# A change to a kernel

A Trainium2 kernel in raw Bass. Each change is traced through the code before it is run; then its result is given, and at the end why.

## The inputs

From the reference program:

~~~python
kernel_name = 'mk_flamingo_gated_d1_seqx_r8_158b79'
~~~

The reference program's inputs, by name, type and shape:

~~~text
x: float32 [4, 256, 256]
ctx_512: float32 [4, 256, 64]
g_xattn: float32 [1]
g_ffn: float32 [1]
L0_xattn_W_k: float32 [64, 64]
L0_xattn_b_k: float32 [64]
L0_xattn_ln_gamma: float32 [256]
L0_xattn_ln_beta: float32 [256]
L0_ffn_gate_weight: float32 [16, 256]
L0_ffn_e_score_correction_bias: float32 [16]
L0_ffn_gate_w: float32 [16, 128, 256]
L0_ffn_up_w: float32 [16, 128, 256]
L0_ffn_down_w: float32 [16, 256, 128]
L0_ffn_sh_gate_w: float32 [256, 256]
L0_ffn_sh_up_w: float32 [256, 256]
L0_ffn_sh_down_w: float32 [256, 256]
~~~

## The kernel

This version passes the check below. Parts that the changes do not touch are left out, as marked.

~~~python
from contextlib import ExitStack
import concourse.bass as bass
from concourse import mybir
F32 = mybir.dt.float32
F32R = mybir.dt.float32r
ALU = mybir.AluOpType
ACT = mybir.ActivationFunctionType
AX = mybir.AxisListType
P = 128
B, S, D = 4, 256, 256
CD = 64
E, FE = 16, 128
FS = 256
GROUPS, TOPK_GROUPS, TOPK = 4, 2, 4
ROUTED_SCALE = 2.5
NT = B * S // P
HALF = 4
HTOK = HALF * P
C = D // P
NSH = FS // P
NF = NSH + E
WCOL = 2 * C * P + D
GU = 2 * C * P
SIM_SCALE = float(D) ** -0.5
LN_EPS, SIM_EPS = 1e-5, 1e-6
PEN = float(2.0 ** 127)
OUT_OF_GROUP = -PEN / 2
WEIGHTED_LAST = (NSH, NSH + 1)
SPLIT_ON_VECTOR = (5, 13)
V_GAMMA, V_BETA, V_BIAS, V_GATES = 0, S, 2 * S, 2 * S + E
VROW = 2 * S + E + 2
def build(nc, x, ctxw, vecs, route_w, w_packed, out):
    x_v = x.rearrange("(t p) d -> p t d", p=P)
    out_v = out.rearrange("(t p) d -> p t d", p=P)
    w_v = w_packed.rearrange("n p c -> p n c")
    weight_rows = nc.dram_tensor("weight_rows", (2 * E, HTOK), F32, kind="Internal").ap()
    with ExitStack() as ctx:
        def sb(name, shape, dt=F32):
            return ctx.enter_context(nc.sbuf_tensor(name, shape, dt))
        def sem(name):
            return ctx.enter_context(nc.semaphore(name))
        bank = [ctx.enter_context(nc.psum_tensor(f"bank{i}", [P, 512], F32)) for i in range(8)]
        gate_ps, up_ps = bank[0:2], bank[2:4]
        acc_ps = [bank[4:6], bank[6:8]]
        kv_ps, kvT_ps = bank[4], bank[5]
        lnT_ps = [bank[0], bank[1], bank[6], bank[7]]
        qT_ps = [bank[2], bank[3], bank[6], bank[7]]
        sim_ps = [bank[0], bank[1], bank[6], bank[7]]
        hT_ps = [bank[2], bank[3], bank[6], bank[7]]
        logitT_ps, logit_ps = [bank[4], bank[6]], [bank[5], bank[7]]
        fin_ps = [bank[4:6], bank[0:2]]
        ident = sb("ident", [P, P])
        fold = sb("fold", [2 * E, E])
        before = sb("before", [P, GROUPS, GROUPS])
        zeros = sb("zeros", [P, HTOK], F32R)
        half_neg = sb("half_neg", [P, 2])
        vec = sb("vec", [P, VROW])
        gamma, beta = vec[:, V_GAMMA:V_GAMMA + S], vec[:, V_BETA:V_BETA + S]
        gates = sb("gates", [P, 2])
        cw = sb("cw", [CD + 1, B * S + CD])
# ... lines 61 to 63 left out
        kvT = sb("kvT", [CD, B * S])
        xs = sb("xs", [P, NT, D])
        ln = sb("ln", [P, NT, D])
# ... lines 67 to 71 left out
        x1 = sb("x1", [P, NT, D])
        hid = sb("hid", [P, NT, D])
# ... lines 74 to 103 left out
        w_hi, w_lo = sb("w_hi", [P, 2, WCOL], F32R), sb("w_lo", [P, 2, WCOL], F32R)
# ... lines 105 to 107 left out
        act_f = sb("act_f", [P, 2, HTOK])
        act_hi, act_lo = sb("act_hi", [P, 2, HTOK], F32R), sb("act_lo", [P, 2, HTOK], F32R)
        ffnT = sb("ffnT", [P, 2, C, HTOK])
# ... lines 111 to 117 left out
        kv_done, kvT_done = sem("kv_done"), sem("kvT_done")
        kv_ready, kvT_ready = sem("kv_ready"), sem("kvT_ready")
        dve_order = sem("dve_order")
        var_ready, rstd_ready = sem("var_ready"), sem("rstd_ready")
        def per_batch(name):
            return [sem(f"{name}{b}") for b in range(B)]
        ln_ready, lnT_done, lnT_ready = per_batch("ln_ready"), per_batch("lnT_done"), per_batch("lnT_ready")
# ... lines 125 to 127 left out
        hid_ready, hT_done = per_batch("hid_ready"), per_batch("hT_done")
        hThi_ready, hTlo_ready = per_batch("hThi_ready"), per_batch("hTlo_ready")
# ... lines 130 to 133 left out
        lo_gu, lo_d = sem("lo_gu"), sem("lo_d")
        gate_done, up_done, down_done = sem("gate_done"), sem("up_done"), sem("down_done")
        silu_done, weighted_done = sem("silu_done"), sem("weighted_done")
        act_done, acthi_done, actlo_done = sem("act_done"), sem("acthi_done"), sem("actlo_done")
        ffn0_ready, ffn1_ready = sem("ffn0_ready"), sem("ffn1_ready")
        fin_done, res_ready = sem("fin_done"), sem("res_ready")
        block = ctx.enter_context(nc.Block())
        def tiles(b):
            return (2 * b, 2 * b + 1)
        def each_step(eng, step, between):
            def straight(first, last):
                for k in range(first, last):
                    step(k, k % 2, k)
                    for piece in between.get(k, ()):
                        piece()
            def loop(first, last):
                with eng.Fori(first // 2, last // 2) as j:
                    for s in range(2):
                        step(2 * j + s, s, first)
            straight(0, NF + 2)
            loop(NF + 2, 2 * NF - 2)
            straight(2 * NF - 2, 2 * NF)
        @block.sync
        def _(sp):
            def load_slice(n, par):
                sp.dma_start(w_raw[:, bass.ds(n, 1), :], w_v[:, bass.ds(n, 1), :]).then_inc(w_in[par], 16)
            def load_row(row, par):
                sp.dma_start(w_row[:, par, :], weight_rows[bass.ds(row, 1), :].partition_broadcast(P)
                             .rearrange("p o t -> p (o t)")).then_inc(row_in[par], 16)
            def write_rows(h):
                sp.wait_ge(blk_ready, h + 1)
                rows = weight_rows[h * E:(h + 1) * E, :].rearrange("(c n) (t q k) -> c q (n t) k", c=2, q=4, k=32)
                for c in range(2):
                    sp.dma_start(rows[c], w_blk[:, h, 32 * c:32 * c + 32]).then_inc(rows_out, 16)
                sp.wait_ge(rows_out, 32 * (h + 1))
            for b in range(B):
                sp.dma_start(xs[:, 2 * b:2 * b + 2, :], x_v[:, 2 * b:2 * b + 2, :]).then_inc(x_in[b], 16)
            ahead = 8
            for n in range(ahead):
                if n >= 2:
                    sp.wait_ge(w_in[n % 2], 16 * (n // 2))
                load_slice(n, n % 2)
            write_rows(0)
            load_row(0, 0)
            load_row(1, 1)
            with sp.Fori(ahead // 2, NF // 2) as j:
                for s in range(2):
                    sp.wait_ge(w_in[s], 16 * j)
                    load_slice(2 * j + s, s)
                    sp.wait_ge(act_done, 2 * j + (s + 1 - ahead + NSH))
                    load_row(2 * j + (s + 2 - ahead), s)
            with sp.Fori(NF // 2, NF // 2 + (ahead - 4) // 2) as j:
                for s in range(2):
                    sp.wait_ge(act_done, 2 * j + (s + 1 - ahead + NSH))
                    load_row(2 * j + (s + 2 - ahead), s)
            write_rows(1)
            with sp.Fori(E // 2, E) as j:
                for s in range(2):
                    sp.wait_ge(act_done, 2 * j + (s - 1 + 2 * NSH))
                    load_row(2 * j + s, s)
            for b in range(B):
                sp.wait_ge(res_ready, b + 1)
                sp.dma_start(out_v[:, 2 * b:2 * b + 2, :], x1[:, 2 * b:2 * b + 2, :]).then_inc(out_done, 16)
            sp.wait_ge(out_done, 16 * B)
        @block.gpsimd
        def _(pool):
# ... lines 200 to 211 left out
            def root(layer, b):
                roots[0] += 1
                pool.wait_ge(var_ready, roots[0])
                t = slice(2 * b, 2 * b + 2)
                nc.gpsimd.tensor_tensor(rstd[:, layer, t], var_eps[:, layer, t], half_neg[:], ALU.pow)\
                  .then_inc(rstd_ready, 1)
            def low(k, n, par, cols, high, done):
                pool.wait_ge(high, k + 1)
                nc.gpsimd.tensor_tensor(w_lo[:, par, cols], w_raw[:, bass.ds(n, 1), cols].rearrange("p o c -> p (o c)"),
                                        w_hi[:, par, cols].bitcast(F32), ALU.subtract).then_inc(done, 1)
            def low_gu(k, n, par):
                low(k, n, par, slice(0, GU), hi_gu, lo_gu)
            def low_d(k, n, par):
                low(k, n, par, slice(GU, WCOL), hi_d, lo_d)
            def step(k, par, first):
                base = 0 if first + 2 < NF else NF
                if first + 2 < 2 * NF:
                    low_gu(k + 2, k + (2 - base), par)
                base = 0 if first + 1 < NF else NF
                if first + 1 < 2 * NF:
                    low_d(k + 1, k + (1 - base), 1 - par)
            for b in range(B):
                root(0, b)
            pool.wait_ge(gwhi_ready, 1)
            nc.gpsimd.tensor_tensor(gw_parts[:, :, E:2 * E], gw[:], gw_parts[:, :, 0:E].bitcast(F32), ALU.subtract)\
              .then_inc(gwlo_ready, 1)
            root(1, 0)
            root(1, 1)
            low_gu(0, 0, 0)
            low_d(0, 0, 0)
            root(2, 0)
            root(2, 1)
            low_gu(1, 1, 1)
            root(1, 2)
            each_step(pool, step, {1: [lambda: root(1, 3)], 6: [lambda: root(2, 2)], 8: [lambda: root(2, 3)]})
        @block.scalar
        def _(act):
            act.dma_start(cw[:], ctxw).then_inc(ctxw_in, 16)
            act.dma_start(vec[:], vecs.partition_broadcast(P).rearrange("p o v -> p (o v)")).then_inc(vec_in, 16)
            act.dma_start(gw[:], route_w.rearrange("(c p) e -> p c e", p=P)).then_inc(gw_in, 16)
            def high(n, par, cols, done):
                nc.scalar.copy(w_hi[:, par, cols], w_raw[:, bass.ds(n, 1), cols].rearrange("p o c -> p (o c)"))\
                  .then_inc(done, 1)
            def high_gu(k, n, par, landed, free=True):
                if landed is not None:
                    act.wait_ge(w_in[par], landed)
                if free:
                    act.wait_ge(up_done, k - 1)
                high(n, par, slice(0, GU), hi_gu)
            def high_d(k, n, par, free=True):
                if free:
                    act.wait_ge(down_done, k - 1)
                high(n, par, slice(GU, WCOL), hi_d)
            def kvT_copy(h):
                act.wait_ge(kvT_done, h + 1)
                nc.scalar.copy(kvT[:, h * HTOK:(h + 1) * HTOK], kvT_ps[0:CD, :]).then_inc(kvT_ready, 1)
            def kv_copy(h):
                act.wait_ge(kv_done, h + 1)
                nc.scalar.copy(kv[:, HALF * h:HALF * h + HALF, :].rearrange("p t d -> p (t d)"),
                               kv_ps[:, 0:HALF * CD]).then_inc(kv_ready, 1)
            def ln_copy(b):
                act.wait_ge(lnT_done[b], 1)
                nc.scalar.copy(lnT[:, b, :, :].rearrange("p c t -> p (c t)"), lnT_ps[b][:, :])\
                  .then_inc(lnT_ready[b], 1)
            def q_copy(b):
                act.wait_ge(qT_done[b], 1)
                nc.scalar.copy(qT[:, b, :], qT_ps[b][0:CD, 0:S]).then_inc(qT_ready[b], 1)
            def softmax_exp(b):
                act.wait_ge(max_ready[b], 1)
                for t in tiles(b):
                    nc.scalar.activation(prob[:, t, :], logit[:, t, :], ACT.Exp, bias=neg_max[:, t:t + 1],
                                         accum_out=exp_sum[:, t:t + 1]).then_inc(exp_ready[b], 1)
            def hidden_high(b):
                act.wait_ge(hT_done[b], 1)
                nc.scalar.copy(hT_hi[:, b // 2, :, b % 2 * S:(b % 2 + 1) * S],
                               hT_ps[b][:, :].rearrange("p (c t) -> p c t", c=C)).then_inc(hThi_ready[b], 1)
            def logitT_copy(h):
                act.wait_ge(logitT_done, h + 1)
                nc.scalar.copy(logitT[:, h, :], logitT_ps[h][0:2 * E, :]).then_inc(logitT_ready, 1)
            def logit_exp(h):
                act.wait_ge(logit_done, h + 1)
                nc.scalar.activation(inv_score[:, h, :, :], logit_ps[h][:, 0:HALF * E].rearrange("p (t e) -> p t e", e=E),
                                     ACT.Exp, scale=-1.0).then_inc(score_ready, 1)
            def step(k, par, first):
                split_here = k not in SPLIT_ON_VECTOR if first < NF else True
                act.wait_ge(gate_done, k + 1)
                if first >= 2:
                    act.wait_ge(act_done, k - 1)
                nc.scalar.activation(silu_g[:, par, :], gate_ps[par][:, :], ACT.Silu).then_inc(silu_done, 1)
                base = 0 if first + 2 < NF else NF
                if first + 2 < 2 * NF:
                    high_gu(k + 2, k + (2 - base), par, None if base else 8 * (k + (2 - par)) + 16)
                if split_here:
                    act.wait_ge(act_done, k + 1)
                    if first >= 2:
                        act.wait_ge(down_done, k - 1)
                    nc.scalar.copy(act_hi[:, par, :], act_f[:, par, :]).then_inc(acthi_done, 1)
                else:
                    table_change[k]()
                base = 0 if first + 1 < NF else NF
                if first + 1 < 2 * NF:
                    high_d(k + 1, k + (1 - base), 1 - par, first >= 1)
            def ffn_copy(h):
                act.wait_ge(down_done, NF * (h + 1))
                nc.scalar.copy(ffnT[:, h, 0, :], acc_ps[h][0][:, :]).then_inc(ffn0_ready, 1)
            table_change = {5: lambda: (softmax_exp(2), softmax_exp(3)), 13: lambda: logit_exp(1)}
            act.wait_ge(vec_in, 16)
            nc.scalar.activation(gates[:], vec[:, V_GATES:V_GATES + 2], ACT.Tanh).then_inc(gates_ready, 1)
            act.wait_ge(gw_in, 16)
            nc.scalar.copy(gw_parts[:, :, 0:E], gw[:]).then_inc(gwhi_ready, 1)
            kv_copy(0)
            kvT_copy(0)
            ln_copy(0)
            ln_copy(1)
            q_copy(0)
            q_copy(1)
            kv_copy(1)
            kvT_copy(1)
            high_gu(0, 0, 0, 16, False)
            ln_copy(2)
            ln_copy(3)
            q_copy(2)
            q_copy(3)
            softmax_exp(0)
            high_d(0, 0, 0, False)
            high_gu(1, 1, 1, 16, False)
            softmax_exp(1)
            hidden_high(0)
            hidden_high(1)
            logitT_copy(0)
            logit_exp(0)
            each_step(act, step, {
                10: [lambda: hidden_high(2)],
                11: [lambda: hidden_high(3)],
                12: [lambda: logitT_copy(1)],
                NF: [lambda: ffn_copy(0)],
            })
            ffn_copy(1)
        @block.vector
        def _(dve):
            order = [0]
            def link(ins):
                order[0] += 1
                ins.then_inc(dve_order, 1)
                dve.wait_ge(dve_order, order[0])
            def mean_var(layer, b, source, scale2, eps):
                for t in tiles(b):
# ... lines 359 to 364 left out
                nc.vector.tensor_scalar(var_eps[:, layer, ts], meanvar[:, layer, ts, 1], scale2, eps,
                                        ALU.mult, ALU.add).then_inc(var_ready, 1)
            def normalise(layer, b, n_root, source, dst, ready):
                dve.wait_ge(rstd_ready, n_root)
                for t in tiles(b):
                    nc.vector.tensor_scalar(dst[:, t, :], source[:, t, :], meanvar[:, layer, t, 0:1],
                                            rstd[:, layer, t:t + 1], ALU.subtract, ALU.mult).then_inc(ready[b], 1)
            def x_stats(b):
                dve.wait_ge(x_in[b], 16)
                mean_var(0, b, lambda t: xs[:, t, :], 1.0, LN_EPS)
            def sim_of(b, t):
                return sim_ps[b][:, (t % 2) * S:(t % 2 + 1) * S]
            def sim_stats(b):
                dve.wait_ge(sim_done[b], 1)
                mean_var(1, b, lambda t: sim_of(b, t), SIM_SCALE ** 2, SIM_EPS)
            def sim_centre(b):
                for t in tiles(b):
                    nc.vector.scalar_tensor_tensor(centred[:, t, :], sim_of(b, t), meanvar[:, 1, t, 0:1], gamma,
                                                   ALU.subtract, ALU.mult).then_inc(sim_read[b], 1)
            def sim_logits(b, n_root):
                ts = slice(2 * b, 2 * b + 2)
                dve.wait_ge(rstd_ready, n_root)
                link(nc.vector.tensor_scalar(sim_rstd[:, ts], rstd[:, 1, ts], SIM_SCALE, None, ALU.mult))
                dve.wait_ge(sim_read[b], 2)
                for t in tiles(b):
                    ins = nc.vector.scalar_tensor_tensor(logit[:, t, :], centred[:, t, :], sim_rstd[:, t:t + 1],
                                                         beta, ALU.mult, ALU.add)
                link(ins)
                nc.vector.tensor_reduce(neg_max[:, ts], logit[:, ts, :], AX.X, ALU.max, negate=True)\
                  .then_inc(max_ready[b], 1)
            def residual(b):
                ts = slice(2 * b, 2 * b + 2)
                dve.wait_ge(exp_ready[b], 2)
                link(nc.vector.reciprocal(exp_rec[:, ts], exp_sum[:, ts]))
                link(nc.vector.tensor_scalar(attn_scale[:, ts], exp_rec[:, ts], gates[:, 0:1], None, ALU.mult))
                for t in tiles(b):
                    ins = nc.vector.scalar_tensor_tensor(x1[:, t, :], prob[:, t, :], attn_scale[:, t:t + 1],
                                                         xs[:, t, :], ALU.mult, ALU.add)
                link(ins)
            def x1_stats(b):
                mean_var(2, b, lambda t: x1[:, t, :], 1.0, LN_EPS)
            def hidden_low(b):
                dve.wait_ge(hThi_ready[b], 1)
                cols = slice(b % 2 * S, (b % 2 + 1) * S)
                nc.vector.tensor_tensor(hT_lo[:, b // 2, :, cols], hT_ps[b][:, :].rearrange("p (c t) -> p c t", c=C),
                                        hT_hi[:, b // 2, :, cols].bitcast(F32), ALU.subtract)\
                  .then_inc(hTlo_ready[b], 1)
            def step(k, par, first):
                dve.wait_ge(silu_done, k + 1)
                gated = silu_g
                late = first in WEIGHTED_LAST
                if not late and not (first < NSH or NF <= first < NF + NSH):
                    routed = k + (1 - NSH if first < NF else 1 - 2 * NSH)
                    dve.wait_ge(row_in[par], 8 * (routed + (1 - par)))
                    nc.vector.tensor_tensor(weighted[:, par, :], silu_g[:, par, :], w_row[:, par, :], ALU.mult)\
                      .then_inc(weighted_done, 1)
                    dve.wait_ge(weighted_done, routed - len(WEIGHTED_LAST))
                    gated = weighted
                dve.wait_ge(up_done, k + 1)
                if first >= 2:
                    dve.wait_ge(actlo_done, k - 1)
                ins = nc.vector.tensor_tensor(act_f[:, par, :], up_ps[par][:, :], gated[:, par, :], ALU.mult)
                if late:
                    link(ins)
                    dve.wait_ge(row_in[par], 16)
                    ins = nc.vector.tensor_tensor(act_f[:, par, :], act_f[:, par, :], w_row[:, par, :], ALU.mult)
                ins.then_inc(act_done, 1)
                if first >= 2:
                    dve.wait_ge(down_done, k - 1)
                if first < NF and k in SPLIT_ON_VECTOR:
                    dve.wait_ge(act_done, k + 1)
                    nc.vector.tensor_copy(act_hi[:, par, :], act_f[:, par, :]).then_inc(acthi_done, 1)
                dve.wait_ge(acthi_done, k + 1)
                nc.vector.tensor_tensor(act_lo[:, par, :], act_f[:, par, :], act_hi[:, par, :].bitcast(F32),
                                        ALU.subtract).then_inc(actlo_done, 1)
            member = choice[:].rearrange("p t (g m) -> p (t g) m", g=GROUPS)
            def rank_groups(h):
                def grid(a):
                    return a.rearrange("p t (g h) -> p t g h", g=GROUPS)
                dve.wait_ge(score_ready, h + 1)
                bias = vec[:, V_BIAS:V_BIAS + E].unsqueeze(1).to_broadcast([P, HALF, E])
                link(nc.vector.tensor_scalar(inv_score[:, h], inv_score[:, h], 1.0, None, ALU.add))
                link(nc.vector.reciprocal(score[:, HALF * h:HALF * h + HALF, :], inv_score[:, h]))
                link(nc.vector.tensor_tensor(choice[:], score[:, HALF * h:HALF * h + HALF, :], bias, ALU.add))
                nc.vector.tensor_tensor(pairs[:, :, 0:3], member[:, :, 0:3], member[:, :, 1:4], ALU.add)
                nc.vector.tensor_tensor(pairs[:, :, 3:5], member[:, :, 0:2], member[:, :, 2:4], ALU.add)
                link(nc.vector.tensor_tensor(pairs[:, :, 5:6], member[:, :, 0:1], member[:, :, 3:4], ALU.add))
                link(nc.vector.tensor_reduce(gscore[:].rearrange("p t g -> p (t g)"), pairs[:], AX.X, ALU.max))
                other = gscore[:].unsqueeze(2).to_broadcast([P, HALF, GROUPS, GROUPS])
                own = gscore[:].unsqueeze(3).to_broadcast([P, HALF, GROUPS, GROUPS])
                nc.vector.tensor_tensor(grid(beats[:]), other, own, ALU.is_gt)
                link(nc.vector.tensor_tensor(grid(ties[:]), other, own, ALU.is_equal))
                earlier = before[:].rearrange("p g h -> p (g h)").unsqueeze(1).to_broadcast([P, HALF, GROUPS * GROUPS])
                link(nc.vector.tensor_tensor(ties[:], ties[:], earlier, ALU.mult))
                link(nc.vector.tensor_tensor(beats[:], beats[:], ties[:], ALU.add))
                link(nc.vector.tensor_reduce(rank[:], beats[:].rearrange("p t (g h) -> p (t g) h", g=GROUPS),
                                             AX.X, ALU.add))
            def mask_groups():
                link(nc.vector.scalar_tensor_tensor(masked[:].rearrange("p t (g m) -> p (t g) m", g=GROUPS),
                                                    rank[:].unsqueeze(2).to_broadcast([P, HALF * GROUPS, E // GROUPS]),
# ... lines 465 to 471 left out
                link(ins)
            def pick_experts(h):
                link(nc.vector.tensor_tensor(picked[:], masked[:], replaced[:], ALU.not_equal))
                link(nc.vector.tensor_tensor(pick_w[:], picked[:], score[:, HALF * h:HALF * h + HALF, :], ALU.mult))
                link(nc.vector.tensor_reduce(w_sum[:], pick_w[:], AX.X, ALU.add))
                link(nc.vector.tensor_scalar(w_sum[:], w_sum[:], 1.0 / ROUTED_SCALE, 1e-20 / ROUTED_SCALE,
                                             ALU.mult, ALU.add))
                link(nc.vector.reciprocal(w_rec[:], w_sum[:]))
                link(nc.vector.tensor_tensor(w_tok[:, h, :, :].rearrange("p e t -> p t e"), pick_w[:],
                                             w_rec[:].unsqueeze(2).to_broadcast([P, HALF, E]), ALU.mult))
                nc.vector.transpose(w_blk[:, h, :], w_tok[:, h, :, :].rearrange("p e t -> p (e t)"))\
                  .then_inc(blk_ready, 1)
            def ffn_copy(h):
                dve.wait_ge(down_done, NF * (h + 1))
                nc.vector.tensor_copy(ffnT[:, h, 1, :], acc_ps[h][1][:, :]).then_inc(ffn1_ready, 1)
            def result(h):
                for b in range(2):
                    t = HALF * h + 2 * b
                    dve.wait_ge(fin_done, 2 * h + b + 1)
                    nc.vector.scalar_tensor_tensor(x1[:, t:t + 2, :].rearrange("p t d -> p (t d)"),
                                                   fin_ps[h][b][:, :], gates[:, 1:2],
                                                   x1[:, t:t + 2, :].rearrange("p t d -> p (t d)"),
                                                   ALU.mult, ALU.add).then_inc(res_ready, 1)
            nc.vector.memset(zeros[:].bitcast(F32), 0.0).then_inc(zeros_ready, 1)
            x_stats(0)
            x_stats(1)
            normalise(0, 0, 1, xs, ln, ln_ready)
            normalise(0, 1, 2, xs, ln, ln_ready)
            dve.wait_ge(ident_ready, 2)
            nc.vector.tensor_tensor(fold[:], ident[0:2 * E, 0:E], ident[0:2 * E, E:2 * E], ALU.add)\
              .then_inc(ident_ready, 1)
            x_stats(2)
            x_stats(3)
            normalise(0, 2, 3, xs, ln, ln_ready)
            normalise(0, 3, 4, xs, ln, ln_ready)
            dve.wait_ge(vec_in, 16)
            sim_stats(0)
            sim_centre(0)
            sim_stats(1)
            sim_logits(0, 5)
            sim_centre(1)
            sim_logits(1, 6)
            dve.wait_ge(gates_ready, 1)
            residual(0)
            x1_stats(0)
            residual(1)
# ... lines 518 to 523 left out
            sim_centre(2)
            dve.wait_ge(consts_ready, 2 + 2 * GROUPS - 1)
            rank_groups(0)
            each_step(dve, step, {
                0: [lambda: mask_groups(), lambda: pick_experts(0)],
                1: [lambda: sim_stats(3), lambda: sim_centre(3)],
                2: [lambda: sim_logits(2, 9)],
                3: [lambda: sim_logits(3, 10)],
                5: [lambda: residual(2)],
                6: [lambda: x1_stats(2)],
                7: [lambda: residual(3)],
                8: [lambda: x1_stats(3)],
                9: [lambda: normalise(2, 2, 11, x1, hid, hid_ready)],
                10: [lambda: normalise(2, 3, 12, x1, hid, hid_ready), lambda: hidden_low(2)],
                11: [lambda: hidden_low(3)],
                14: [lambda: rank_groups(1)],
                15: [mask_groups],
                16: [lambda: pick_experts(1)],
                NF: [lambda: ffn_copy(0)],
                NF + 1: [lambda: result(0)],
            })
            ffn_copy(1)
            result(1)
        @block.tensor
        def _(pe):
            wk = cw[:, B * S:B * S + CD]
            def project(h):
                for t in range(HALF):
                    last = nc.tensor.matmul(kv_ps[:, t * CD:(t + 1) * CD], cw[:, (HALF * h + t) * P:(HALF * h + t + 1) * P],
                                            wk, start=True, stop=True)
                last.then_inc(kv_done, 1)
                nc.tensor.matmul(kvT_ps[0:CD, :], wk, cw[:, h * HTOK:(h + 1) * HTOK], start=True, stop=True)\
                  .then_inc(kvT_done, 1)
            def transposes(b, dst, source, ready, done):
                for i, t in enumerate(tiles(b)):
                    pe.wait_ge(ready[b], i + 1)
                    for c in range(C):
                        last = nc.tensor.transpose(dst[b][:, c * S + i * P:c * S + (i + 1) * P],
                                                   source[:, t, c * P:(c + 1) * P], ident[:])
                last.then_inc(done[b], 1)
            def query(b):
                pe.wait_ge(lnT_ready[b], 1)
                pe.wait_ge(kv_ready, b // 2 + 1)
                for c in range(C):
                    last = nc.tensor.matmul(qT_ps[b][0:CD, 0:S], kv[:, 2 * b + c, :], lnT[:, b, c, :],
                                            start=(c == 0), stop=(c == C - 1))
                last.then_inc(qT_done[b], 1)
            def similarity(b):
                pe.wait_ge(qT_ready[b], 1)
                pe.wait_ge(kvT_ready, b // 2 + 1)
                for i in range(2):
                    last = nc.tensor.matmul(sim_ps[b][:, i * S:(i + 1) * S], qT[:, b, i * P:(i + 1) * P],
                                            kvT[:, b * S:(b + 1) * S], start=True, stop=True)
                last.then_inc(sim_done[b], 1)
            def hidden(b):
                pe.wait_ge(sim_read[b], 2)
                transposes(b, hT_ps, hid, hid_ready, hT_done)
            def route(h):
                for b in (2 * h, 2 * h + 1):
                    pe.wait_ge(hThi_ready[b], 1)
                pe.wait_ge(gwlo_ready, 1)
                pe.wait_ge(kv_ready, 2)
                pe.wait_ge(kvT_ready, 2)
                moving = [(c, m) for m in (hT_hi, hT_lo) for c in range(C)]
                for i, (c, m) in enumerate(moving):
                    if i == C:
                        for b in (2 * h, 2 * h + 1):
                            pe.wait_ge(hTlo_ready[b], 1)
                    last = nc.tensor.matmul(logitT_ps[h][0:2 * E, :], gw_parts[:, c, :], m[:, h, c, :],
                                            start=(i == 0), stop=(i == len(moving) - 1))
                last.then_inc(logitT_done, 1)
            def route_back(h):
                pe.wait_ge(logitT_ready, h + 1)
                pe.wait_ge(ident_ready, 3)
                for t in range(HALF):
                    last = nc.tensor.matmul(logit_ps[h][:, t * E:(t + 1) * E], logitT[:, h, t * P:(t + 1) * P],
                                            fold[:], start=True, stop=True)
                last.then_inc(logit_done, 1)
            def product(dst, w0, moving, par):
                for i, (m_hi, m_lo) in enumerate(moving):
                    cols = slice(w0 + i * P, w0 + (i + 1) * P)
                    for r, (w, m) in enumerate(((w_hi, m_hi), (w_hi, m_lo), (w_lo, m_hi))):
                        last = nc.tensor.matmul(dst, w[:, par, cols], m, start=i == r == 0,
                                                stop=i == len(moving) - 1 and r == 2, skip_group_check=True)
                return last
            def gate_up(k, par, half, first):
                pe.wait_ge(hi_gu, k + 1)
                pe.wait_ge(lo_gu, k + 1)
                moving = [(hT_hi[:, half, c, :], hT_lo[:, half, c, :]) for c in range(C)]
                if first >= 2:
                    pe.wait_ge(silu_done, k - 1)
                product(gate_ps[par][:, :], 0, moving, par).then_inc(gate_done, 1)
                if first == 0:
                    route_back(0)
                if first >= 2:
                    pe.wait_ge(act_done, k - 1)
                product(up_ps[par][:, :], C * P, moving, par).then_inc(up_done, 1)
            def down(k, par, half, start):
                pe.wait_ge(hi_d, k + 1)
                pe.wait_ge(acthi_done, k + 1)
                parts = ((w_hi, act_hi, None), (w_lo, act_hi, lo_d), (w_hi, act_lo, actlo_done))
                for i, (w, m, ready) in enumerate(parts):
                    if ready is not None:
                        pe.wait_ge(ready, k + 1)
                    for c in range(C):
                        cols = slice(GU + c * P, GU + (c + 1) * P)
                        last = nc.tensor.matmul(acc_ps[half][c][:, :], w[:, par, cols], m[:, par, :],
                                                start=start and i == 0, stop=i == 2, skip_group_check=True)
                last.then_inc(down_done, 1)
            def step(k, par, first):
                gate_up(k, par, int(first >= NF), first)
                if first == 1:
                    pe.wait_ge(score_ready, 1)
                if first == NF + 1:
                    pe.wait_ge(score_ready, 2)
                if first >= 1:
                    down(k - 1, 1 - par, int(first - 1 >= NF), first - 1 in (0, NF))
            def finish(h):
                pe.wait_ge(ffn0_ready, h + 1)
                pe.wait_ge(ffn1_ready, h + 1)
                for b in range(2):
                    if h == 1:
                        pe.wait_ge(silu_done, 2 * NF - 1 + b)
                    for i in range(2):
                        for c in range(C):
                            tok = slice((2 * b + i) * P, (2 * b + i + 1) * P)
                            last = nc.tensor.transpose(fin_ps[h][b][:, i * D + c * P:i * D + (c + 1) * P],
                                                       ffnT[:, h, c, tok], ident[:])
                    last.then_inc(fin_done, 1)
            def keep_warm(n):
                for i in range(n):
                    last = nc.tensor.matmul(bank[5][:, :], zeros[:, 0:P], zeros[:], start=True, stop=True)
                last.then_inc(warm_done, 1)
            pe.wait_ge(ctxw_in, 16)
            project(0)
            pe.wait_ge(ident_ready, 2)
            transposes(0, lnT_ps, ln, ln_ready, lnT_done)
            transposes(1, lnT_ps, ln, ln_ready, lnT_done)
            query(0)
            query(1)
            similarity(0)
            similarity(1)
            pe.wait_ge(kvT_ready, 1)
            project(1)
            transposes(2, lnT_ps, ln, ln_ready, lnT_done)
            transposes(3, lnT_ps, ln, ln_ready, lnT_done)
            for b in (2, 3):
                query(b)
            for b in (2, 3):
                similarity(b)
            pe.wait_ge(zeros_ready, 1)
            keep_warm(26)
            hidden(0)
            hidden(1)
            route(0)
            each_step(pe, step, {
                10: [lambda: hidden(2)],
                11: [lambda: hidden(3)],
                12: [lambda: route(1)],
                13: [lambda: route_back(1)],
                NF + 1: [lambda: finish(0)],
            })
            down(2 * NF - 1, 1, 1, False)
            finish(1)
def kernel(x, ctx_512, g_xattn, g_ffn, L0_xattn_W_k, L0_xattn_b_k, L0_xattn_ln_gamma, L0_xattn_ln_beta,
           L0_ffn_gate_weight, L0_ffn_e_score_correction_bias, L0_ffn_gate_w, L0_ffn_up_w, L0_ffn_down_w,
           L0_ffn_sh_gate_w, L0_ffn_sh_up_w, L0_ffn_sh_down_w):
    import numpy as np
    import concourse.bacc as bacc
    from concourse.bass_utils import run_bass_kernel_spmd as run
    def arr(a):
        return np.asarray(a)
    def slices(gate, up, down):
        n = gate.shape[0]
        parts = [w.transpose(0, 2, 1).reshape(n, C, P, P).transpose(0, 2, 1, 3).reshape(n, P, C * P)
# ... lines 699 to 703 left out
    wk = np.concatenate([arr(L0_xattn_W_k).T, arr(L0_xattn_b_k).reshape(1, CD)], axis=0)
# ... lines 705 to 716 left out
    args = [nc.dram_tensor(k, v.shape, F32, kind="ExternalInput").ap() for k, v in arrays.items()]
    out = nc.dram_tensor("out", (tokens, D), F32, kind="ExternalOutput").ap()
# ... lines 719 to 722 left out
~~~

## The check

Each version is built for the chip and then run in the instruction-level simulator with its race detector on. The run must end, and the outputs must be finite and agree with the reference within bounds. A version can fail by a data race, a semaphore race, a deadlock, NaN or inf, wrong values, a read of memory that it has not written, or a refusal by the build. The simulator fills memory that was never written with NaN and refuses most reads of bytes that still belong to an earlier tile.

## Change 1, to the kernel above

~~~diff
--- before.py
+++ after.py
@@ -26,7 +26,7 @@
 PEN = float(2.0 ** 127)
 OUT_OF_GROUP = -PEN / 2
 WEIGHTED_LAST = (NSH, NSH + 1)
-SPLIT_ON_VECTOR = (5, 13)
+SPLIT_ON_VECTOR = (7, 15)
 V_GAMMA, V_BETA, V_BIAS, V_GATES = 0, S, 2 * S, 2 * S + E
 VROW = 2 * S + E + 2
 def build(nc, x, ctxw, vecs, route_w, w_packed, out):
@@ -48,7 +48,7 @@
         sim_ps = [bank[0], bank[1], bank[6], bank[7]]
         hT_ps = [bank[2], bank[3], bank[6], bank[7]]
         logitT_ps, logit_ps = [bank[4], bank[6]], [bank[5], bank[7]]
-        fin_ps = [bank[4:6], bank[0:2]]
+        fin_ps = [bank[4], bank[5], bank[0], bank[1]]
         ident = sb("ident", [P, P])
         fold = sb("fold", [2 * E, E])
         before = sb("before", [P, GROUPS, GROUPS])
@@ -140,6 +140,12 @@
         block = ctx.enter_context(nc.Block())
         def tiles(b):
             return (2 * b, 2 * b + 1)
+        def batch_cols(b):
+            return slice(b % 2 * S, (b % 2 + 1) * S)
+        def spans(first):
+            return (slice(0, S), slice(S, HTOK)) if first == 2 * NF - 1 else (slice(0, HTOK),)
+        def summed(b):
+            return NF if b < 2 else 2 * NF + 1
         def each_step(eng, step, between):
             def straight(first, last):
                 for k in range(first, last):
@@ -243,7 +249,7 @@
             root(2, 1)
             low_gu(1, 1, 1)
             root(1, 2)
-            each_step(pool, step, {1: [lambda: root(1, 3)], 6: [lambda: root(2, 2)], 8: [lambda: root(2, 3)]})
+            each_step(pool, step, {1: [lambda: root(1, 3)], 8: [lambda: root(2, 2)], 10: [lambda: root(2, 3)]})
         @block.scalar
         def _(act):
             act.dma_start(cw[:], ctxw).then_inc(ctxw_in, 16)
@@ -262,9 +268,9 @@
                 if free:
                     act.wait_ge(down_done, k - 1)
                 high(n, par, slice(GU, WCOL), hi_d)
-            def kvT_copy(h):
-                act.wait_ge(kvT_done, h + 1)
-                nc.scalar.copy(kvT[:, h * HTOK:(h + 1) * HTOK], kvT_ps[0:CD, :]).then_inc(kvT_ready, 1)
+            def kvT_copy(b):
+                act.wait_ge(kvT_done, b + 1)
+                nc.scalar.copy(kvT[:, b * S:(b + 1) * S], kvT_ps[0:CD, batch_cols(b)]).then_inc(kvT_ready, 1)
             def kv_copy(h):
                 act.wait_ge(kv_done, h + 1)
                 nc.scalar.copy(kv[:, HALF * h:HALF * h + HALF, :].rearrange("p t d -> p (t d)"),
@@ -302,33 +308,37 @@
                 if first + 2 < 2 * NF:
                     high_gu(k + 2, k + (2 - base), par, None if base else 8 * (k + (2 - par)) + 16)
                 if split_here:
-                    act.wait_ge(act_done, k + 1)
                     if first >= 2:
                         act.wait_ge(down_done, k - 1)
-                    nc.scalar.copy(act_hi[:, par, :], act_f[:, par, :]).then_inc(acthi_done, 1)
+                    for s, toks in enumerate(spans(first)):
+                        act.wait_ge(act_done, k + (s + 1))
+                        nc.scalar.copy(act_hi[:, par, toks], act_f[:, par, toks]).then_inc(acthi_done, 1)
                 else:
                     table_change[k]()
                 base = 0 if first + 1 < NF else NF
                 if first + 1 < 2 * NF:
                     high_d(k + 1, k + (1 - base), 1 - par, first >= 1)
-            def ffn_copy(h):
-                act.wait_ge(down_done, NF * (h + 1))
-                nc.scalar.copy(ffnT[:, h, 0, :], acc_ps[h][0][:, :]).then_inc(ffn0_ready, 1)
-            table_change = {5: lambda: (softmax_exp(2), softmax_exp(3)), 13: lambda: logit_exp(1)}
+            def ffn_copy(b):
+                act.wait_ge(down_done, summed(b))
+                nc.scalar.copy(ffnT[:, b // 2, 0, batch_cols(b)], acc_ps[b // 2][0][:, batch_cols(b)])\
+                  .then_inc(ffn0_ready, 1)
+            table_change = {7: lambda: (softmax_exp(2), softmax_exp(3)), 15: lambda: logit_exp(1)}
             act.wait_ge(vec_in, 16)
             nc.scalar.activation(gates[:], vec[:, V_GATES:V_GATES + 2], ACT.Tanh).then_inc(gates_ready, 1)
             act.wait_ge(gw_in, 16)
             nc.scalar.copy(gw_parts[:, :, 0:E], gw[:]).then_inc(gwhi_ready, 1)
             kv_copy(0)
+            ln_copy(0)
             kvT_copy(0)
-            ln_copy(0)
+            q_copy(0)
             ln_copy(1)
-            q_copy(0)
+            kvT_copy(1)
             q_copy(1)
             kv_copy(1)
-            kvT_copy(1)
             high_gu(0, 0, 0, 16, False)
+            kvT_copy(2)
             ln_copy(2)
+            kvT_copy(3)
             ln_copy(3)
             q_copy(2)
             q_copy(3)
@@ -341,12 +351,12 @@
             logitT_copy(0)
             logit_exp(0)
             each_step(act, step, {
-                10: [lambda: hidden_high(2)],
-                11: [lambda: hidden_high(3)],
-                12: [lambda: logitT_copy(1)],
-                NF: [lambda: ffn_copy(0)],
+                11: [lambda: hidden_high(2), lambda: hidden_high(3)],
+                13: [lambda: logitT_copy(1)],
+                NF: [lambda: ffn_copy(0), lambda: ffn_copy(1)],
             })
-            ffn_copy(1)
+            ffn_copy(2)
+            ffn_copy(3)
         @block.vector
         def _(dve):
             order = [0]
@@ -423,20 +433,25 @@
                 dve.wait_ge(up_done, k + 1)
                 if first >= 2:
                     dve.wait_ge(actlo_done, k - 1)
-                ins = nc.vector.tensor_tensor(act_f[:, par, :], up_ps[par][:, :], gated[:, par, :], ALU.mult)
+                for toks in spans(first):
+                    ins = nc.vector.tensor_tensor(act_f[:, par, toks], up_ps[par][:, toks], gated[:, par, toks],
+                                                  ALU.mult)
+                    if not late:
+                        ins.then_inc(act_done, 1)
                 if late:
                     link(ins)
                     dve.wait_ge(row_in[par], 16)
                     ins = nc.vector.tensor_tensor(act_f[:, par, :], act_f[:, par, :], w_row[:, par, :], ALU.mult)
-                ins.then_inc(act_done, 1)
+                    ins.then_inc(act_done, 1)
                 if first >= 2:
                     dve.wait_ge(down_done, k - 1)
                 if first < NF and k in SPLIT_ON_VECTOR:
                     dve.wait_ge(act_done, k + 1)
                     nc.vector.tensor_copy(act_hi[:, par, :], act_f[:, par, :]).then_inc(acthi_done, 1)
-                dve.wait_ge(acthi_done, k + 1)
-                nc.vector.tensor_tensor(act_lo[:, par, :], act_f[:, par, :], act_hi[:, par, :].bitcast(F32),
-                                        ALU.subtract).then_inc(actlo_done, 1)
+                for s, toks in enumerate(spans(first)):
+                    dve.wait_ge(acthi_done, k + (s + 1))
+                    nc.vector.tensor_tensor(act_lo[:, par, toks], act_f[:, par, toks],
+                                            act_hi[:, par, toks].bitcast(F32), ALU.subtract).then_inc(actlo_done, 1)
             member = choice[:].rearrange("p t (g m) -> p (t g) m", g=GROUPS)
             def rank_groups(h):
                 def grid(a):
@@ -481,17 +496,15 @@
                                              w_rec[:].unsqueeze(2).to_broadcast([P, HALF, E]), ALU.mult))
                 nc.vector.transpose(w_blk[:, h, :], w_tok[:, h, :, :].rearrange("p e t -> p (e t)"))\
                   .then_inc(blk_ready, 1)
-            def ffn_copy(h):
-                dve.wait_ge(down_done, NF * (h + 1))
-                nc.vector.tensor_copy(ffnT[:, h, 1, :], acc_ps[h][1][:, :]).then_inc(ffn1_ready, 1)
-            def result(h):
-                for b in range(2):
-                    t = HALF * h + 2 * b
-                    dve.wait_ge(fin_done, 2 * h + b + 1)
-                    nc.vector.scalar_tensor_tensor(x1[:, t:t + 2, :].rearrange("p t d -> p (t d)"),
-                                                   fin_ps[h][b][:, :], gates[:, 1:2],
-                                                   x1[:, t:t + 2, :].rearrange("p t d -> p (t d)"),
-                                                   ALU.mult, ALU.add).then_inc(res_ready, 1)
+            def ffn_copy(b):
+                dve.wait_ge(down_done, summed(b))
+                nc.vector.tensor_copy(ffnT[:, b // 2, 1, batch_cols(b)], acc_ps[b // 2][1][:, batch_cols(b)])\
+                  .then_inc(ffn1_ready, 1)
+            def result(b):
+                dve.wait_ge(fin_done, b + 1)
+                own = x1[:, 2 * b:2 * b + 2, :].rearrange("p t d -> p (t d)")
+                nc.vector.scalar_tensor_tensor(own, fin_ps[b][:, :], gates[:, 1:2], own, ALU.mult, ALU.add)\
+                  .then_inc(res_ready, 1)
             nc.vector.memset(zeros[:].bitcast(F32), 0.0).then_inc(zeros_ready, 1)
             x_stats(0)
             x_stats(1)
@@ -503,12 +516,12 @@
             x_stats(2)
             x_stats(3)
             normalise(0, 2, 3, xs, ln, ln_ready)
-            normalise(0, 3, 4, xs, ln, ln_ready)
             dve.wait_ge(vec_in, 16)
             sim_stats(0)
             sim_centre(0)
+            normalise(0, 3, 4, xs, ln, ln_ready)
+            sim_logits(0, 5)
             sim_stats(1)
-            sim_logits(0, 5)
             sim_centre(1)
             sim_logits(1, 6)
             dve.wait_ge(gates_ready, 1)
@@ -527,23 +540,24 @@
             each_step(dve, step, {
                 0: [lambda: mask_groups(), lambda: pick_experts(0)],
                 1: [lambda: sim_stats(3), lambda: sim_centre(3)],
-                2: [lambda: sim_logits(2, 9)],
-                3: [lambda: sim_logits(3, 10)],
-                5: [lambda: residual(2)],
-                6: [lambda: x1_stats(2)],
-                7: [lambda: residual(3)],
-                8: [lambda: x1_stats(3)],
-                9: [lambda: normalise(2, 2, 11, x1, hid, hid_ready)],
-                10: [lambda: normalise(2, 3, 12, x1, hid, hid_ready), lambda: hidden_low(2)],
-                11: [lambda: hidden_low(3)],
-                14: [lambda: rank_groups(1)],
-                15: [mask_groups],
-                16: [lambda: pick_experts(1)],
-                NF: [lambda: ffn_copy(0)],
-                NF + 1: [lambda: result(0)],
+                4: [lambda: sim_logits(2, 9)],
+                5: [lambda: sim_logits(3, 10)],
+                7: [lambda: residual(2)],
+                8: [lambda: x1_stats(2)],
+                9: [lambda: residual(3)],
+                10: [lambda: x1_stats(3)],
+                11: [lambda: normalise(2, 2, 11, x1, hid, hid_ready), lambda: normalise(2, 3, 12, x1, hid, hid_ready)],
+                12: [lambda: hidden_low(2), lambda: hidden_low(3)],
+                15: [lambda: rank_groups(1)],
+                16: [mask_groups],
+                17: [lambda: pick_experts(1)],
+                NF: [lambda: ffn_copy(0), lambda: ffn_copy(1)],
+                NF + 1: [lambda: result(0), lambda: result(1)],
             })
-            ffn_copy(1)
-            result(1)
+            ffn_copy(2)
+            ffn_copy(3)
+            result(2)
+            result(3)
         @block.tensor
         def _(pe):
             wk = cw[:, B * S:B * S + CD]
@@ -552,7 +566,8 @@
                     last = nc.tensor.matmul(kv_ps[:, t * CD:(t + 1) * CD], cw[:, (HALF * h + t) * P:(HALF * h + t + 1) * P],
                                             wk, start=True, stop=True)
                 last.then_inc(kv_done, 1)
-                nc.tensor.matmul(kvT_ps[0:CD, :], wk, cw[:, h * HTOK:(h + 1) * HTOK], start=True, stop=True)\
+            def project_transposed(b):
+                nc.tensor.matmul(kvT_ps[0:CD, batch_cols(b)], wk, cw[:, b * S:(b + 1) * S], start=True, stop=True)\
                   .then_inc(kvT_done, 1)
             def transposes(b, dst, source, ready, done):
                 for i, t in enumerate(tiles(b)):
@@ -570,7 +585,7 @@
                 last.then_inc(qT_done[b], 1)
             def similarity(b):
                 pe.wait_ge(qT_ready[b], 1)
-                pe.wait_ge(kvT_ready, b // 2 + 1)
+                pe.wait_ge(kvT_ready, b + 1)
                 for i in range(2):
                     last = nc.tensor.matmul(sim_ps[b][:, i * S:(i + 1) * S], qT[:, b, i * P:(i + 1) * P],
                                             kvT[:, b * S:(b + 1) * S], start=True, stop=True)
@@ -583,7 +598,10 @@
                     pe.wait_ge(hThi_ready[b], 1)
                 pe.wait_ge(gwlo_ready, 1)
                 pe.wait_ge(kv_ready, 2)
-                pe.wait_ge(kvT_ready, 2)
+                pe.wait_ge(kvT_ready, B)
+                if h == 1:
+                    pe.wait_ge(hTlo_ready[2], 1)
+                    pe.wait_ge(hTlo_ready[3], 1)
                 moving = [(c, m) for m in (hT_hi, hT_lo) for c in range(C)]
                 for i, (c, m) in enumerate(moving):
                     if i == C:
@@ -618,18 +636,19 @@
                 if first >= 2:
                     pe.wait_ge(act_done, k - 1)
                 product(up_ps[par][:, :], C * P, moving, par).then_inc(up_done, 1)
-            def down(k, par, half, start):
+            def down(k, par, half, start, token_spans=spans(0)):
                 pe.wait_ge(hi_d, k + 1)
-                pe.wait_ge(acthi_done, k + 1)
-                parts = ((w_hi, act_hi, None), (w_lo, act_hi, lo_d), (w_hi, act_lo, actlo_done))
-                for i, (w, m, ready) in enumerate(parts):
-                    if ready is not None:
-                        pe.wait_ge(ready, k + 1)
-                    for c in range(C):
-                        cols = slice(GU + c * P, GU + (c + 1) * P)
-                        last = nc.tensor.matmul(acc_ps[half][c][:, :], w[:, par, cols], m[:, par, :],
-                                                start=start and i == 0, stop=i == 2, skip_group_check=True)
-                last.then_inc(down_done, 1)
+                pe.wait_ge(lo_d, k + 1)
+                for s, toks in enumerate(token_spans):
+                    pe.wait_ge(acthi_done, k + (s + 1))
+                    for i, (w, m) in enumerate(((w_hi, act_hi), (w_lo, act_hi), (w_hi, act_lo))):
+                        if m is act_lo:
+                            pe.wait_ge(actlo_done, k + (s + 1))
+                        for c in range(C):
+                            cols = slice(GU + c * P, GU + (c + 1) * P)
+                            last = nc.tensor.matmul(acc_ps[half][c][:, toks], w[:, par, cols], m[:, par, toks],
+                                                    start=start and i == 0, stop=i == 2, skip_group_check=True)
+                    last.then_inc(down_done, 1)
             def step(k, par, first):
                 gate_up(k, par, int(first >= NF), first)
                 if first == 1:
@@ -638,18 +657,18 @@
                     pe.wait_ge(score_ready, 2)
                 if first >= 1:
                     down(k - 1, 1 - par, int(first - 1 >= NF), first - 1 in (0, NF))
-            def finish(h):
-                pe.wait_ge(ffn0_ready, h + 1)
-                pe.wait_ge(ffn1_ready, h + 1)
-                for b in range(2):
-                    if h == 1:
-                        pe.wait_ge(silu_done, 2 * NF - 1 + b)
-                    for i in range(2):
-                        for c in range(C):
-                            tok = slice((2 * b + i) * P, (2 * b + i + 1) * P)
-                            last = nc.tensor.transpose(fin_ps[h][b][:, i * D + c * P:i * D + (c + 1) * P],
-                                                       ffnT[:, h, c, tok], ident[:])
-                    last.then_inc(fin_done, 1)
+            def finish(b):
+                copied = 2 if b < 2 else b + 1
+                pe.wait_ge(ffn0_ready, copied)
+                pe.wait_ge(ffn1_ready, copied)
+                if b >= 2:
+                    pe.wait_ge(silu_done, 2 * NF - 3 + b)
+                for i in range(2):
+                    for c in range(C):
+                        tok = slice((b % 2 * 2 + i) * P, (b % 2 * 2 + i + 1) * P)
+                        last = nc.tensor.transpose(fin_ps[b][:, i * D + c * P:i * D + (c + 1) * P],
+                                                   ffnT[:, b // 2, c, tok], ident[:])
+                last.then_inc(fin_done, 1)
             def keep_warm(n):
                 for i in range(n):
                     last = nc.tensor.matmul(bank[5][:, :], zeros[:, 0:P], zeros[:], start=True, stop=True)
@@ -658,15 +677,20 @@
             project(0)
             pe.wait_ge(ident_ready, 2)
             transposes(0, lnT_ps, ln, ln_ready, lnT_done)
+            project_transposed(0)
+            query(0)
             transposes(1, lnT_ps, ln, ln_ready, lnT_done)
-            query(0)
+            similarity(0)
+            pe.wait_ge(kvT_ready, 1)
+            project_transposed(1)
             query(1)
-            similarity(0)
             similarity(1)
-            pe.wait_ge(kvT_ready, 1)
+            pe.wait_ge(kv_ready, 1)
             project(1)
-            transposes(2, lnT_ps, ln, ln_ready, lnT_done)
-            transposes(3, lnT_ps, ln, ln_ready, lnT_done)
+            for b in (2, 3):
+                pe.wait_ge(kvT_ready, b)
+                project_transposed(b)
+                transposes(b, lnT_ps, ln, ln_ready, lnT_done)
             for b in (2, 3):
                 query(b)
             for b in (2, 3):
@@ -677,14 +701,14 @@
             hidden(1)
             route(0)
             each_step(pe, step, {
-                10: [lambda: hidden(2)],
-                11: [lambda: hidden(3)],
-                12: [lambda: route(1)],
-                13: [lambda: route_back(1)],
-                NF + 1: [lambda: finish(0)],
+                12: [lambda: hidden(2), lambda: hidden(3)],
+                13: [lambda: route(1)],
+                14: [lambda: route_back(1)],
+                NF + 1: [lambda: finish(0), lambda: finish(1)],
             })
-            down(2 * NF - 1, 1, 1, False)
-            finish(1)
+            down(2 * NF - 1, 1, 1, False, spans(2 * NF - 1))
+            finish(2)
+            finish(3)
 def kernel(x, ctx_512, g_xattn, g_ffn, L0_xattn_W_k, L0_xattn_b_k, L0_xattn_ln_gamma, L0_xattn_ln_beta,
            L0_ffn_gate_weight, L0_ffn_e_score_correction_bias, L0_ffn_gate_w, L0_ffn_up_w, L0_ffn_down_w,
            L0_ffn_sh_gate_w, L0_ffn_sh_up_w, L0_ffn_sh_down_w):
~~~

### Trace

1. Hunks in order.
- `SPLIT_ON_VECTOR` becomes (7, 15).
- `fin_ps` becomes a flat list: banks 4, 5, 0, 1.
- New helpers `batch_cols`, `spans`, `summed`.
- Pool: root(2,2) and root(2,3) move to after steps 8 and 10.
- ACT: `kvT_copy` is per batch (bank 5 halves). The split copy runs over `spans`. `ffn_copy` is per batch. Table-change keys are 7 and 15. The early order and the `between` tables change.
- DVE: `act_f` and `act_lo` run over spans (`act_done`, `actlo_done`). `ffn_copy` and `result` are per batch. normalise(0,3) and sim_logits(0) are reordered. The `between` table changes.
- PE: `project_transposed(b)`; `similarity` waits `kvT_ready` b+1; `route` gains waits; `down` has spans and an earlier `lo_d` wait; `finish` is per batch; the start order and the `between` table change.

2. Start on PE, bank 5. Could a new half be written while ACT reads the other half? The Trainium skill's PSUM page says two engines collide per bank and quadrant, even on disjoint columns. project_transposed(0) writes columns 0:256 and `kvT_done` is 1; kvT_copy(0) makes `kvT_ready` 1. project_transposed(1) follows `pe.wait_ge(kvT_ready, 1)`. For b=2 and 3, `pe.wait_ge(kvT_ready, b)` requires 2 and 3. Each write comes after the previous copy. `keep_warm` on bank 5 follows similarity(3), which waits for `kvT_ready` 4. Closed.

3. Start, other banks. query(0) waits `lnT_ready[0]`, so similarity(0) into bank 0 follows ln_copy(0). query(1) waits `lnT_ready[1]`, so similarity(1) may take bank 1. project(1) rewrites bank 4 after `kv_ready` 1. Banks 6 and 7 hold lnT, then qT, then sim; these uses are separated by `lnT_ready[b]` and `qT_ready[b]`.

4. Does the start deadlock?
- ACT order: kv0, ln0, kvT0, q0, ln1, kvT1, q1, kv1, high_gu, kvT2, ln2, kvT3, ln3, q2, q3.
- PE order: project(0), T0, pt0, query0, T1, sim0, pt1, query1, sim1, project(1), pt2, T2, pt3, T3, query2, query3.

Each ACT wait on PE names an instruction whose own waits on ACT are met by earlier ACT entries: sim0 needs q0 and kvT0, pt3 needs kvT2. T3 needs `ln_ready[3]`, now issued after sim_centre(0). That needs `sim_done[0]`, and PE reaches it long before T3. Closed.

5. Roots. `rstd_ready` 5 is root(1,0), after `var_ready` 5 from sim_stats(0). sim_logits(0,5) needs only that, although sim_stats(1) now follows. normalise(0,3) needs 4. Later pool order is root(1,3)=10, root(2,2)=11, root(2,3)=12, and DVE emits sim_stats(3), x1_stats(2), x1_stats(3) in that order. `mean_var` is partly left out, but its printed increment is once per call. Some DVE lines before `sim_centre(2)` are also left out; the diff does not alter them.

6. Middle schedule: can a piece wait on a later piece?
- DVE puts sim_logits(2) and (3) after steps 4 and 5. ACT step 7 runs both softmaxes. DVE residual(2) follows DVE step 7.
- Pool after step 8 waits for x1_stats(2) after DVE step 8. That step's `up_done` 9 needs `lo_gu` 9, from pool step 6.
- Pool after step 10 waits for x1_stats(3). DVE step 10 needs `lo_gu` 11, from pool step 8.
- ACT after step 11 waits for `hT_done[2]`, issued after PE step 12. That PE step needs `hi_gu` 13 (ACT step 10), `silu_done` 11, `hi_d` 12 (ACT step 10), `acthi_done` 12 (ACT step 11), `actlo_done` 12 (DVE step 11) and `lo_d` 12 (pool step 10). Nothing comes from ACT step 12, so there is no cycle.
- PE hidden(2) and (3) need `hid_ready`, from DVE after step 11, and that needs roots 11 and 12.

7. Bank 6 is both `hT_ps[2]` and `logitT_ps[1]`. Does route(1) overwrite it under hidden_low(2), now after DVE step 12? The lines `pe.wait_ge(hTlo_ready[2], 1)` and `[3]` stand before the first matmul, and hThi waits precede them. PE step 13 needs only ACT and DVE step 12 and pool step 11, so those increments can arrive. Bank 7 (`hT_ps[3]`, then `logit_ps[1]`) is covered by the same waits.

8. route_back(1) follows PE step 14 and needs logitT_copy(1), after ACT step 13. ACT step 15 calls `table_change[15]`, waiting for `logit_done` 2. DVE ranks after step 15, masks after 16 and picks after 17. SP write_rows(1) then needs `blk_ready` 2. Row 16 waits for `act_done` 19 and is first used at k=20: routed is 17, and the wait is `row_in[0]` 144 = 9 loads. The DVE picks before then, so there is no cycle. PE step 19 waits for `score_ready` 2 before down(18) takes banks 6 and 7.

9. `acthi_done` has two producers. At k=7, ACT has made 7 and DVE waited for them in step 6; DVE adds the eighth. ACT's ninth needs `act_done` 9, issued after DVE's own `acthi_done` wait for 8. The same order holds around k=15, so the counts are unambiguous.

10. Last step, k=35: `spans(35)` gives two 256-column slices.
- DVE raises `act_done` to 36, 37; ACT copies each and raises `acthi_done` to 36, 37; DVE raises `actlo_done` to 36, 37.
- Is `act_hi` free? ACT waits for `down_done` 34, and down(33) was its last reader in slot 1.
- DVE act_lo reads after `acthi_done`, which follows `act_done`, so the DVE's own write has completed.
- down(35) uses `start` False, so the split adds to bits already set over the whole bank by down(18). `down_done` ends at 37, equal to `summed(2)`.
- In the `late` steps the first product gets only `link`, and `act_done` is raised once by the second. `w_row` parity 1 needs 256 = 16 loads.

11. Tail. ffn_copy(0) and (1) wait for `down_done` 18, from PE step 18. finish(0) waits for both ffn counts at 2, so banks 4 and 5 are wholly read before either is rewritten. finish(2) waits for counts of 3 and `silu_done` 35, which frees bank 0; its `ffnT` columns 0:256 are exactly those of ffn_copy(2). finish(3) waits for counts of 4 and `silu_done` 36 for bank 1. ffn_copy(3) meanwhile reads banks 6 (ACT) and 7 (DVE), apart from bank 0. result(b) waits for `fin_done` b+1, and SP for `res_ready` b+1.

12. `down` now waits for `lo_d` first. Pool makes low_d(k) in step k-1, after ACT's `hi_d`; neither depends on that down. The default `spans(0)` is the full slice. New operands are column slices legal for their engines.

13. No fault follows. The riskiest new access is route(1) writing bank 6 after the delayed hidden_low(2); the two `hTlo_ready` waits close it. The forecast is a pass, with residual doubt from left-out buffer declarations.

Verdict before the run: it passes the check (chance of passing: 93 in 100).

### Result

The version passed the check.

## Why change 1 passed

A near version failed with a data race:

~~~text
PsumBankConflict: PSUM bank conflict (core 0): Activation READ(bank5) and the earlier PE WRITE(bank5) both use PSUM bank 5, partitions 0-31, and nothing orders them: the earlier instruction is PE instruction #32 and engine Activation is only synchronized with PE instructions through #27.
Prior Instruction I-1374 :  PE Matmult wait:S[kvT_ready]>=2 out=[dt.float32@bank5_set+256:[[512, 64], [1, 256]]] in=[dt.float32@cw_set+768:[[1088, 65], [1, 256]], dt.float32@cw_set+1024:[[1088, 65], [1, 64]]] start_tensor_calc=True stop_tensor_calc=True tile_size=(128, 64) tile_position=(0, 0)  update:S[kvT_done]++1
[cut]
~~~

From that version to this one:

~~~diff
--- before.py
+++ after.py
@@ -146,5 +146,5 @@
             return (slice(0, S), slice(S, HTOK)) if first == 2 * NF - 1 else (slice(0, HTOK),)
         def summed(b):
-            return (NF, NF, 2 * NF, 2 * NF + 1)[b]
+            return NF if b < 2 else 2 * NF + 1
         def each_step(eng, step, between):
             def straight(first, last):
@@ -600,4 +600,7 @@
                 pe.wait_ge(kv_ready, 2)
                 pe.wait_ge(kvT_ready, B)
+                if h == 1:
+                    pe.wait_ge(hTlo_ready[2], 1)
+                    pe.wait_ge(hTlo_ready[3], 1)
                 moving = [(c, m) for m in (hT_hi, hT_lo) for c in range(C)]
                 for i, (c, m) in enumerate(moving):
@@ -656,6 +659,7 @@
                     down(k - 1, 1 - par, int(first - 1 >= NF), first - 1 in (0, NF))
             def finish(b):
-                pe.wait_ge(ffn0_ready, b + 1)
-                pe.wait_ge(ffn1_ready, b + 1)
+                copied = 2 if b < 2 else b + 1
+                pe.wait_ge(ffn0_ready, copied)
+                pe.wait_ge(ffn1_ready, copied)
                 if b >= 2:
                     pe.wait_ge(silu_done, 2 * NF - 3 + b)
@@ -678,4 +682,5 @@
             transposes(1, lnT_ps, ln, ln_ready, lnT_done)
             similarity(0)
+            pe.wait_ge(kvT_ready, 1)
             project_transposed(1)
             query(1)
@@ -684,5 +689,5 @@
             project(1)
             for b in (2, 3):
-                pe.wait_ge(kvT_ready, b - 1)
+                pe.wait_ge(kvT_ready, b)
                 project_transposed(b)
                 transposes(b, lnT_ps, ln, ln_ready, lnT_done)
~~~

The easiest place to break was bank 5, which now takes `kvT_ps` in halves: `project_transposed(b)` writes one half while ACT may still copy the other. The Trainium skill's PSUM page makes any two engines in one bank and quadrant collide, disjoint columns included.

In the near version the wait was `pe.wait_ge(kvT_ready, b - 1)`. The message shows PE instruction #32 with `S[kvT_ready]>=2`, output at `bank5_set+256` and input at `cw_set+768`: that is b=3. Two finished copies, b=0 and b=1, satisfied it, so the write to columns 256:512 was unordered with an ACT read of bank 5. The read is likely `kvT_copy(2)` on columns 0:256, since `kvT_copy(3)` waits for `kvT_done` 4, which that write itself raises.

Here `pe.wait_ge(kvT_ready, b)` asks for 3 at b=3, so `kvT_copy(2)` must finish first. For b=1 and b=2 the order already comes from `similarity(0)` and `similarity(1)`, which wait for `kvT_ready` 1 and 2 through `pe.wait_ge(kvT_ready, b + 1)`. Only b=3 depended on the changed number.

On a chip. No chip run of this version is shown, and a pass in the simulator leaves that open.

The trace in hindsight. The forecast was right. Step 2 decided it: it tested bank 5 by bank and quadrant and closed each half with `pe.wait_ge(kvT_ready, b)`, requiring 2 and 3; the 3 at b=3 is the count the near version lacked. Step 13 named another access as riskiest, `route(1)` on bank 6; its `hTlo_ready` waits also hold. Step 5 rested partly on left-out lines of `mean_var` and of the DVE stretch before `sim_centre(2)`; step 13 left doubt about undisplayed buffer declarations. The pass settles these for this check.

To carry over. When a PSUM bank is split into column halves that one engine writes and another copies out, check that each write waits for the count of the last copy of the other half, or that this copy waits until both halves are written, because disjoint columns of one bank and quadrant still conflict.
